# A change to a kernel

A Trainium2 kernel in raw Bass. Each change is traced through the code before it is run; then its result is given, and at the end why.

## The inputs

From the reference program:

~~~python
kernel_name = 'mk_vit_tower_d1_tok_img768_r4_dd4955'
~~~

The reference program's inputs, by name, type and shape:

~~~text
x: float32 [64, 3, 112, 112]
L0_tok_ln_gamma: float32 [3840]
L0_tok_ln_beta: float32 [3840]
L0_tok_W: float32 [3840, 192]
L0_tok_b: float32 [192]
L0_attn_w_attn: float32 [192, 576]
L0_attn_b_attn: float32 [576]
L0_attn_w_proj: float32 [192, 192]
L0_attn_b_proj: float32 [192]
L0_ffn_Ws: float32 [192, 8]
L0_ffn_bs: float32 [8]
L0_ffn_W1: float32 [8, 192, 768]
L0_ffn_b1: float32 [8, 768]
L0_ffn_W2: float32 [8, 768, 192]
L0_ffn_b2: float32 [8, 192]
~~~

## The kernel

This version passes the check below. Parts that the changes do not touch are left out, as marked.

~~~python
from collections import namedtuple
from contextlib import ExitStack
import concourse.bass as bass
from concourse import mybir
from concourse.alu_op_type import AluOpType as ALU
F32 = mybir.dt.float32
BF16 = mybir.dt.bfloat16
I32 = mybir.dt.int32
U32 = mybir.dt.uint32
ACT = mybir.ActivationFunctionType
AX = mybir.AxisListType.X
IMAGES, CH, SIDE, PATCH = 64, 3, 112, 16
GRID = SIDE // PATCH
SEQ = GRID * GRID
TOKENS = IMAGES * SEQ
DIM = 192
HALF = DIM // 2
HEADS, DH = 12, 16
GROUPS, HG = 2, 6
EXPERTS, FFN = 8, 768
SHIFTS = 5
PATCH_DIM = PATCH * PATCH * SHIFTS * CH
LN_EPS = 1e-5
PAIRS = IMAGES // 2
SLOT = 64
PAIR_TOKENS = 2 * SEQ
SPAN = SEQ + SLOT
BLOCKS = -(-TOKENS // 128)
LAST_ROWS = TOKENS - (BLOCKS - 1) * 128
CHUNKS = 8
MULTIPLICITIES = (5, 4, 3, 1)
TILE = 128
TILES = (TOKENS + EXPERTS * (TILE - 1)) // TILE
FT = FFN // 128
FH = FT // 2
ROW = 2 * DIM
VALUES = 5
INDEX, PROB = slice(0, 2), slice(2, 5)
EARLY = PAIRS - 4
SKIP = 8192
Step = namedtuple("Step", "n half par quad ring")
def window():
    pixels = []
    for r in range(-1, PATCH + 1):
        for q in range(-1, PATCH + 1):
            if 0 <= r < PATCH or 0 <= q < PATCH:
                m = sum(0 <= r + dr < PATCH and 0 <= q + dq < PATCH
                        for dr, dq in ((0, 0), (0, 1), (0, -1), (1, 0), (-1, 0)))
                pixels += [(m, r, q, c) for c in range(CH)]
    place, multiplicity, base = {}, [], 0
    for m in MULTIPLICITIES:
# ... lines 52 to 56 left out
        base += rows
    return place, multiplicity
WINDOW, MULTIPLICITY = window()
KROWS = len(MULTIPLICITY)
SHIFTED = sum(m > 1 for m in MULTIPLICITY)
LOAD_ROWS = 128
LOAD_SHIFTED = -(-SHIFTED // 16) * 16
_at = 0
def _columns(n):
    global _at
    _at += n
    return slice(_at - n, _at)
C_IDENT = _columns(128)
C_IOTA = _columns(128)
C_BEFORE = _columns(128)
C_HEADS = _columns(HG)
C_FIRST = _columns(EXPERTS)
C_PAIR = _columns(PAIRS)
C_MEAN = _columns(1)
C_VALID = _columns(1)
C_JUNK = _columns(1)
C_TOKEN = _columns(1)
C_PICK = _columns(1)
C_POWER = _columns(1)
C_EPS = _columns(1)
C_WIDTH = _at
def at_least(eng, sem, value):
    if not isinstance(value, int) or value > 0:
        eng.wait_ge(sem, value)
FIRST_BLOCK = Step(0, 0, 0, 0, 0)
def is_first(step):
    return isinstance(step.n, int) and step.n == 0
def fixed_steps(i, count):
    def at(k):
        n = i + k
        return Step(n, n // 2, n % 2, n // 4, n % 4) if 0 <= n < count else None
    return at
def moving_steps(j, u):
    def at(k):
        c = 5 + u + k
        return Step(j * 4 + c, j * 2 + c // 2, c % 2, j + c // 4, c % 4)
    return at
def blocks_loop(eng, body):
    trips = (BLOCKS - 8) // 4
    for i in range(-3, 5):
        body(fixed_steps(i, BLOCKS))
    with eng.Fori(0, trips) as j:
        for u in range(4):
            body(moving_steps(j, u))
    for i in range(5 + 4 * trips, BLOCKS - 1):
        body(fixed_steps(i, BLOCKS))
def pairs_loop(eng, body, block_body, blocks_first=False):
    for i in range(-1, 5):
        steps = [(body, fixed_steps(i, PAIRS))]
        if 0 <= i < 4:
            steps.insert(0 if blocks_first else 1, (block_body, fixed_steps(BLOCKS - 1 + i, BLOCKS)))
        for step, at in steps:
            step(at)
    with eng.Fori(0, (PAIRS - 8) // 4) as j:
        for u in range(4):
            body(moving_steps(j, u))
    for i in range(PAIRS - 3, PAIRS + 3):
        body(fixed_steps(i, PAIRS))
def tiles_loop(eng, body):
    for i in range(-2, 5):
        body(fixed_steps(i, TILES))
    with eng.Fori(0, (TILES - 8) // 4) as j:
        for u in range(4):
            body(moving_steps(j, u))
    for i in range(TILES - 3, TILES + 1):
        body(fixed_steps(i, TILES))
def build(nc, consts, xcol, wtok, gamma_beta, tok_b, wqkv, wproj, wrouter, w1, b1, w2, b2, out):
    assert PAIRS % 4 == 0 and TILES % 4 == 0
    with ExitStack() as ctx:
        def sb(name, shape, dt=F32):
            return ctx.enter_context(nc.sbuf_tensor(name, shape, dt))
        def bank(name):
            return ctx.enter_context(nc.psum_tensor(name, [128, 512], F32))
        def sem(name):
            return ctx.enter_context(nc.semaphore(name))
        h0_dram = nc.dram_tensor("token_h0", [TOKENS, DIM], F32, kind="Internal").ap()
        rows_dram = nc.dram_tensor("token_rows", [TOKENS, ROW], F32, kind="Internal").ap()
        out_rows = out.rearrange("b s d -> (b s) d")
        cst = sb("cst", [128, C_WIDTH])
        ident = cst[:, C_IDENT]
        gb = sb("gb", [KROWS, 2, CHUNKS, SHIFTS])
        gam, bet = gb[:, 0], gb[:, 1]
        tokb = sb("tokb", [1, DIM])
        ones = sb("ones", [128, 128])
        weff = sb("weff", [KROWS, CHUNKS, DIM + 1])
        c1 = sb("c1", [128, DIM])
        c0 = sb("c0", [128, DIM])
        wqkv_sb = sb("wqkv_sb", [HALF + 1, 2, 3 * DIM])
        wproj_sb = sb("wproj_sb", [HALF + 1, 2, DIM])
        wrouter_sb = sb("wrouter_sb", [HALF + 1, 2, EXPERTS])
        w2_sb = sb("w2_sb", [128, EXPERTS, FT, DIM])
        wt_in = w2_sb[:].rearrange("k e f d -> k (e f) d")[:, 0:CHUNKS * SHIFTS, :]\
# ... lines 154 to 185 left out
        logits = sb("logits", [128, PAIRS, EXPERTS])
        qk_ps, v_ps, s0_ps, s1_ps, pt0_ps, pt1_ps, o_ps, t3_ps = (
            bank(n) for n in ("qk_ps", "v_ps", "s0_ps", "s1_ps", "pt0_ps", "pt1_ps", "o_ps", "t3_ps"))
        s_ps, pt_ps = (s0_ps, s1_ps), (pt0_ps, pt1_ps)
        pj_ps = o_ps[:, 256:256 + DIM]
        lg_ps = t3_ps[:, 256:256 + EXPERTS]
        y_ps, t1_ps, c1_ps, c0_ps = (pt0_ps, pt1_ps, v_ps, o_ps), t3_ps, s0_ps, s1_ps
        r_mx = sb("r_mx", [128, PAIRS])
        r_sh = sb("r_sh", [128, PAIRS, EXPERTS])
# ... lines 195 to 240 left out
        g = [sb(f"g{i}", [128, ROW]) for i in range(4)]
        gT = sb("gT", [128, 2, 128])
        hT = [sb(f"hT{i}", [128, FT, TILE]) for i in range(2)]
        yb = sb("yb", [128, DIM])
        g_at = [sb(f"g_at{i}", [128, 1], U32) for i in range(4)]
        s_at = [sb(f"s_at{i}", [128, 1], U32) for i in range(2)]
        res = [sb(f"res{i}", [128, DIM]) for i in range(2)]
        consts_in, gb_in, wq_in, w2_in = sem("consts_in"), sem("gb_in"), sem("wq_in"), sem("w2_in")
        b1_in = sem("b1_in")
        wt_in_sem = [sem(f"wt_in{c}") for c in range(CHUNKS)]
# ... lines 251 to 281 left out
        g_in = [sem(f"g_in{i}") for i in range(4)]
        gt_mm, gT_done, up_mm, gelu_done, down_mm = (
            sem("gt_mm"), sem("gT_done"), sem("up_mm"), sem("gelu_done"), sem("down_mm"))
        yb_done, res_done = sem("yb_done"), sem("res_done")
        g_at_done, s_at_done = sem("g_at_done"), sem("s_at_done")
        res_out = [sem(f"res_out{i}") for i in range(2)]
        waited = [sem("waited_dve"), sem("waited_pool")]
        def apart(eng):
            eng.sem_inc(waited[0 if eng is nc.vector else 1], 1)
        def tile_values(eng, values, ready):
            for n in range(0, PAIRS, 8):
                for v in range(values.start, values.stop):
                    ins = eng.tensor_tensor(tile_v[:, n:n + 8, v, :], tile_oh[:, n:n + 8, :],
                                            vals[:, n:n + 8, v].unsqueeze(2).to_broadcast([128, 8, TILES]), ALU.mult)
                ins.then_inc(ready, 1)
        block = ctx.enter_context(nc.Block())
        @block.sync
        def _(sp):
            sp.dma_start(gb[:], gamma_beta).then_inc(gb_in, 16)
            for c in range(CHUNKS):
                sp.dma_start(wt_in[:, c, 0], wtok[:, c, 0]).then_inc(wt_in_sem[c], 16)
                sp.dma_start(wt_in[0:LOAD_SHIFTED, c, 1:], wtok[0:LOAD_SHIFTED, c, 1:]).then_inc(wt_in_sem[c], 16)
            def load_x(b):
                at_least(sp, tok_mm, b.n - 3)
                at_least(sp, sq_done, b.n - 3)
                src = xcol[bass.ds(b.n, 1)].rearrange("a k c t -> (a k) c t")
                sp.dma_start(x_in_mem[b.ring], src).then_inc(x_in[b.ring], 16)
            def store_embedding(b):
                sp.wait_ge(hb_done, b.n + 1)
                rows = LAST_ROWS if isinstance(b.n, int) and b.n == BLOCKS - 1 else 128
                sp.dma_start(h0_dram[bass.ds(b.n * 128, rows), :], hb[b.par][0:rows, :]).then_inc(hb_out[b.par], 16)
            def block_body(block):
                if b := block(3):
                    load_x(b)
                if b := block(-1):
                    store_embedding(b)
            blocks_loop(sp, block_body)
            def load_second_layer(p):
                if isinstance(p.n, int) and p.n == 0:
                    sp.wait_ge(c0_half_mm, 1)
                    sp.wait_ge(centred, CHUNKS)
                    sp.dma_start(b2_sb[:], b2.unsqueeze(0).to_broadcast([128, EXPERTS, DIM])).then_inc(w2_in, 16)
                    sp.dma_start(b1_sb[:], b1).then_inc(b1_in, 16)
                width = EXPERTS * FT * DIM // PAIRS
                part = bass.ds(p.n * width, width)
                sp.dma_start(w2_sb[:].rearrange("k e f d -> k (e f d)")[:, part],
                             w2.rearrange("k e f d -> k (e f d)")[:, part]).then_inc(w2_in, 16)
            def load_embedding(p):
                if isinstance(p.n, int) and p.n == 0:
                    for i in range(2):
                        sp.wait_ge(hb_out[i], 16 * ((BLOCKS + 1 - i) // 2))
                at_least(sp, h1_done, p.n - 3)
                for a in range(2):
                    sp.dma_start(h0[p.ring][a * SLOT:a * SLOT + SEQ, :],
                                 h0_dram[bass.ds(p.n * PAIR_TOKENS + a * SEQ, SEQ), :]).then_inc(h0_in[p.ring], 16)
            def store_rows(p):
                sp.wait_ge(xn2_done, p.n + 1)
                for a in range(2):
                    sp.dma_start(rows_dram[bass.ds(p.n * PAIR_TOKENS + a * SEQ, SEQ), :],
                                 row[p.par][a * SLOT:a * SLOT + SEQ, :]).then_inc(row_out[p.par], 16)
            def body(pair):
                if p := pair(-1):
                    load_embedding(p)
                if p := pair(0):
                    load_second_layer(p)
                if p := pair(-3):
                    store_rows(p)
            pairs_loop(sp, body, block_body, blocks_first=True)
            sp.wait_ge(eid_done, 1)
            def tile_body(tile):
                if t := tile(2):
                    at_least(sp, up_mm, 2 * (t.n - 1))
                    e = sp.value_load(eid[0:1, bass.ds(t.n, 1)], min_val=0, max_val=EXPERTS - 1)
                    sp.dma_start(w1s[t.par], w1[bass.ds(e, 1)].rearrange("e k f -> (e k) f"))\
                        .then_inc(w1_in[t.par], 16)
            tiles_loop(sp, tile_body)
            for i in range(2):
                sp.wait_ge(row_out[i], 32 * (PAIRS // 2))
                sp.wait_ge(res_out[i], 16 * (TILES // 2))
        @block.tensor
        def _(pe):
            def sum_beta(first):
                for s in range(SHIFTS):
                    for i in range(2):
                        c = first + i
                        if s == 0:
                            pe.wait_ge(wt_in_sem[c], 32)
                        rows = KROWS if s == 0 else SHIFTED
                        mm = pe.matmul(c0_ps[i * 64:(i + 1) * 64, 0:DIM],
                                       bet[0:rows, c, s:s + 1].to_broadcast([rows, 64]), wt_in[0:rows, c, s, :],
                                       start=(first == 0 and s == 0), stop=(first == CHUNKS - 2 and s == SHIFTS - 1))
                return mm
            pe.wait_ge(init_done, 1)
            pe.wait_ge(gb_in, 16)
            for c in range(CHUNKS):
                if c % 2 == 0 and c < CHUNKS - 2:
                    sum_beta(c)
                pe.wait_ge(weff_step, 2 * (SHIFTS - 1) * (c // 2 + 1) - 1 + c % 2)
# ... lines 380 to 383 left out
            def fold_beta():
                pe.wait_ge(c0_half_sb, 1)
                pe.wait_ge(consts_in, 32)
                pe.matmul(c0_ps[:, 256:256 + DIM], cst[:, C_PICK].to_broadcast([128, 128]), c0_half[:, :],
                          start=True, stop=False)
                pe.matmul(c0_ps[:, 256:256 + DIM], ones[0:1, :], tokb[:, :], start=False, stop=True).then_inc(c0_mm, 1)
            def tokens(b):
                pe.wait_ge(x_in[b.ring], 16 * (b.quad + 1))
                at_least(pe, hb_done, b.n - 3)
                y = y_ps[b.ring]
                for c in range(CHUNKS):
                    if isinstance(b.n, int) and b.n == 0:
                        pe.wait_ge(centred, c + 1)
                    pe.matmul(y[:, 0:DIM + 1], xt[b.ring][:, c, :], weff[:, c, :],
                              start=(c == 0), stop=(c == CHUNKS - 1))
                pe.wait_ge(sqr_done, b.n + 1)
                pe.matmul(y[:, DIM + 1:DIM + 2], sqr[b.par][:, :], cst[0:KROWS, C_MEAN],
                          start=True, stop=True).then_inc(tok_mm, 1)
            def turn(src, dst, n, ready, done):
                pe.wait_ge(ready, n + 1)
                for k in range(2):
                    mm = pe.transpose(dst[0:HALF, k * 128:(k + 1) * 128],
                                      src[:, k * HALF:(k + 1) * HALF], ident)
                mm.then_inc(done, 1)
            def block_body(block):
                if b := block(0):
                    tokens(b)
                    if isinstance(b.n, int) and b.n == 0:
                        fold_beta()
                if b := block(-3):
                    at_least(pe, xnT_done, b.n)
                    if isinstance(b.n, int) and b.n == BLOCKS - 1:
                        pe.wait_ge(lg_done, 1)
                    turn(xn[b.par], t1_ps, b.n, xn_done, t1_mm)
            blocks_loop(pe, block_body)
            def project_qk(p):
                pe.wait_ge(xp_done, p.n + 1)
                at_least(pe, qk_sb, p.n)
                for m in range(2 * GROUPS):
                    for k in range(2):
                        kr = HALF + 1 - k
                        mm = pe.matmul(qk_ps[0:HALF, m * PAIR_TOKENS:(m + 1) * PAIR_TOKENS],
                                       wqkv_sb[0:kr, k, m * HALF:(m + 1) * HALF], xp[p.par][0:kr, k, 0:PAIR_TOKENS],
                                       start=(k == 0), stop=(k == 1))
                mm.then_inc(qk_mm, 1)
            def project_v(p, a):
                if a == 0:
                    if isinstance(p.n, int) and p.n == 0:
                        pe.wait_ge(hb_done, BLOCKS - 2)
                    at_least(pe, v_sb, p.n)
                for odd in range(2):
                    w = slice(2 * DIM + odd * HALF, 2 * DIM + (odd + 1) * HALF)
                    for k in range(2):
                        kr = HALF + 1 - k
                        mm = pe.matmul(v_ps[odd * SLOT:(odd + 1) * SLOT, a * HALF:(a + 1) * HALF],
                                       xp[p.par][0:kr, k, a * SEQ:a * SEQ + SLOT], wqkv_sb[0:kr, k, w],
                                       start=(k == 0), stop=(k == 1))
                if a == 1:
                    mm.then_inc(v_mm, 1)
            def scores(p):
                pe.wait_ge(km_done, p.n + 1)
                for gr in range(GROUPS):
                    at_least(pe, ssub, 2 * p.n - 1 + gr)
                    for a in range(2):
                        mm = pe.matmul(s_ps[gr][a * SLOT:(a + 1) * SLOT, 0:HG * SEQ],
                                       qk[p.par][:, 2 * gr, a * SEQ:a * SEQ + SLOT],
                                       km[:, gr, a].rearrange("k h t -> k (h t)"), start=True, stop=True)
                    mm.then_inc(s_mm, 1)
            def turn_probs(p):
                for gr in range(GROUPS):
                    pe.wait_ge(p_done, 2 * p.n + 1 + gr)
                    at_least(pe, pt_sb, 2 * p.n - 1 + gr)
                    for i in range(HG // 2):
                        hp = gr * (HG // 2) + i
                        mm = pe.transpose(pt_ps[gr][:, i * 128:(i + 1) * 128],
                                          pr[:, 2 * hp:2 * hp + 2, :].rearrange("p h t -> p (h t)"), ident)
                    mm.then_inc(pt_mm, 1)
            def mix(p):
                pe.wait_ge(v_sb, p.n + 1)
                at_least(pe, h1_done, p.n)
                for hp in range(HG):
                    if hp % (HG // 2) == 0:
                        pe.wait_ge(pt_sb, 2 * p.n + 1 + hp // (HG // 2))
                    row0, half = hp % 3 * 2 * DH, hp // 3
                    for a in range(2):
                        at = half * 128 + a * SLOT
                        mm = pe.matmul(o_ps[row0:row0 + 2 * DH, at:at + SEQ], vb[p.ring][:, a, hp, :],
                                       prT[:, hp, a * SLOT:a * SLOT + SEQ], start=True, stop=True)
                mm.then_inc(pv_mm, 1)
            def project(p):
                pe.wait_ge(oT_done, p.n + 1)
                for k in range(2):
                    kr = HALF + 1 - k
                    mm = pe.matmul(pj_ps, oT[0:kr, k, :], wproj_sb[0:kr, k, :],
                                   start=(k == 0), stop=(k == 1))
                mm.then_inc(pj_mm, 1)
            def router(p):
                pe.wait_ge(x2T_done, p.n + 1)
                for k in range(2):
                    kr = HALF + 1 - k
                    mm = pe.matmul(lg_ps, x2T[0:kr, k, :], wrouter_sb[0:kr, k, :],
                                   start=(k == 0), stop=(k == 1))
                mm.then_inc(lg_mm, 1)
            def body(pair):
                if p := pair(0):
                    if isinstance(p.n, int) and p.n == 0:
                        pe.wait_ge(wq_in, 16 * 3)
                    project_qk(p)
                if p := pair(-1):
                    scores(p)
                if p := pair(-2):
                    if isinstance(p.n, int) and p.n == 0:
                        pe.wait_ge(hb_done, BLOCKS)
                    turn_probs(p)
                if p := pair(0):
                    project_v(p, 0)
                if p := pair(-2):
                    mix(p)
                if p := pair(-3):
                    if isinstance(p.n, int) and p.n < 2:
                        pe.wait_ge(xnT_done, BLOCKS - 1 + p.n)
                    at_least(pe, lg_done, p.n)
                    turn(row[p.par], t3_ps, p.n, xn2_done, t3_mm)
                if p := pair(0):
                    project_v(p, 1)
                if p := pair(-2):
                    project(p)
                if p := pair(-3):
                    router(p)
# ... lines 513 to 518 left out
            def place(values, dst, ready, done):
                for n in range(PAIRS):
                    if n % 8 == 0:
                        pe.wait_ge(slots_ready, n // 8 + 1)
                        pe.wait_ge(ready, n // 8 + 1)
                    mm = pe.matmul(dst[:, 0:TILES * (values.stop - values.start)], slot_oh[:, n, :],
                                   tile_v[:, n, values, :].rearrange("p v t -> p (v t)"),
                                   start=(n == 0), stop=(n == PAIRS - 1))
                mm.then_inc(done, 1)
# ... lines 528 to 531 left out
            def turn_rows(t):
                pe.wait_ge(g_in[t.ring], 16 * (t.quad + 1))
                at_least(pe, gT_done, t.n)
                pe.transpose(t3_ps[:, 0:128], g[t.ring][:, 0:128], ident)
                pe.transpose(t3_ps[0:DIM - 128, 128:256], g[t.ring][:, 128:DIM], ident).then_inc(gt_mm, 1)
            def up(t):
                pe.wait_ge(gT_done, t.n + 1)
                if isinstance(t.n, int) and t.n == 1:
                    pe.wait_ge(prob_read, 1)
                pe.wait_ge(w1_in[t.par], 16 * (t.half + 1))
                for hb in range(2):
                    at_least(pe, gelu_done, 2 * (t.n - 2) + 1 + hb)
                    for i in range(FH):
                        f = hb * FH + i
                        pe.matmul(h_ps[t.par][hb][:, i * TILE:(i + 1) * TILE], w1s[t.par][:, f * 128:(f + 1) * 128],
                                  gT[:, 0, :], start=(i == 0), stop=False, skip_group_check=True)
                for i in range(FH):
                    for hb in range(2):
                        r = slice(hb * 64, hb * 64 + 64)
                        mm = pe.matmul(h_ps[t.par][hb][:, i * TILE:(i + 1) * TILE],
                                       w1s[t.par][r, FFN + i * 128:FFN + (i + 1) * 128], gT[r, 1, :],
                                       start=False, stop=True, skip_group_check=True)
                        if i == FH - 1:
                            mm.then_inc(up_mm, 1)
            def down(t):
                e = pe.value_load(eid[0:1, bass.ds(t.n, 1)], min_val=0, max_val=EXPERTS - 1)
                at_least(pe, yb_done, t.n - 1)
                for f in range(FT):
                    if f % FH == 0:
                        pe.wait_ge(gelu_done, 2 * t.n + 1 + f // FH)
                    mm = pe.matmul(out_ps[t.par][:, 0:DIM], hT[t.par][:, f, :],
                                   w2_sb[:, bass.ds(e, 1), f, :].rearrange("p e d -> p (e d)"),
                                   start=(f == 0), stop=(f == FT - 1))
                mm.then_inc(down_mm, 1)
            def tile_body(tile):
                if t := tile(0):
                    up(t)
                    if isinstance(t.n, int) and t.n == 0:
                        place(PROB, v_ps, prob_ready, prob_placed)
                if t := tile(1):
                    turn_rows(t)
                if t := tile(-1):
                    down(t)
            pe.wait_ge(eid_done, 1)
            tiles_loop(pe, tile_body)
        @block.scalar
        def _(act):
            act.dma_start(tokb[:], tok_b.rearrange("(a d) -> a d", a=1)).then_inc(consts_in, 16)
            act.wait_ge(gb_in, 16)
            for c in range(CHUNKS):
                if c == 1:
                    act.dma_start(cst[:], consts).then_inc(consts_in, 16)
                act.wait_ge(wt_in_sem[c], 32)
                act.activation(weff[:, c, 0:DIM], wt_in[0:KROWS, c, 0, :], ACT.Copy, scale=gam[:, c, 0:1])\
                    .then_inc(weff_first, 1)
            def square(b):
                act.wait_ge(x_in[b.ring], 16 * (b.quad + 1))
                at_least(act, sqr_done, b.n - 1)
                act.activation(sq[b.par][:], xt[b.ring], ACT.Square).then_inc(sq_done, 1)
            square(FIRST_BLOCK)
            act.wait_ge(c0_half_mm, 1)
            act.copy(c0_half[:], c0_ps[:, 0:DIM]).then_inc(c0_half_sb, 1)
            act.dma_start(wqkv_sb[:], wqkv).then_inc(wq_in, 16)
            act.dma_start(wproj_sb[:], wproj).then_inc(wq_in, 16)
            act.dma_start(wrouter_sb[:], wrouter).then_inc(wq_in, 16)
            def copy_block(b):
                act.wait_ge(t1_mm, b.n + 1)
                act.copy(xnT[:, :, bass.ds(b.n * 128, 128)],
                         t1_ps[0:HALF, 0:256].rearrange("k (a t) -> k a t", a=2)).then_inc(xnT_done, 1)
            def copy_pair(p):
                act.wait_ge(xnT_done, min(BLOCKS, (p.n * PAIR_TOKENS + SPAN - 1) // 128 + 1)
                            if isinstance(p.n, int) else BLOCKS)
                at_least(act, v_mm, p.n - 1)
                act.copy(xp[p.par][0:HALF, :, :], xnT[:, :, bass.ds(p.n * PAIR_TOKENS, SPAN)]).then_inc(xp_done, 1)
            def copy_turned(dst, src, ready, used, n, done):
                act.wait_ge(ready, n + 1)
                at_least(act, used, n)
                act.copy(dst[0:HALF, :, :].rearrange("k a t -> k (a t)"), src[0:HALF, 0:256]).then_inc(done, 1)
            def exps(p, gr):
                act.wait_ge(ssub, 2 * p.n + 1 + gr)
                at_least(act, p_done, 2 * p.n - 1 + gr)
                act.activation(ex[:, gr], ss[:, gr], ACT.Exp, scale=float(DH) ** -0.5).then_inc(exp_done, 1)
            def copy_qk(p):
                act.wait_ge(qk_mm, p.n + 1)
                at_least(act, s_mm, 2 * p.n - 2)
                at_least(act, km_done, p.n - 1)
                act.copy(qk[p.par][:, :, 0:PAIR_TOKENS],
                         qk_ps[0:HALF, 0:4 * PAIR_TOKENS].rearrange("k (m t) -> k m t", m=4)).then_inc(qk_sb, 1)
            def copy_probs(p):
                at_least(act, pv_mm, p.n)
                for gr in range(GROUPS):
                    act.wait_ge(pt_mm, 2 * p.n + 1 + gr)
                    act.copy(prT[:, gr * 3:gr * 3 + 3, :].rearrange("p h s -> p (h s)"),
                             pt_ps[gr][:, 0:384]).then_inc(pt_sb, 1)
            def copy_mixed(p):
                act.wait_ge(pv_mm, p.n + 1)
                at_least(act, pj_mm, p.n)
                def tokens_of(x):
                    return x.rearrange("k (h a t) -> k h a t", h=2, a=2)[:, :, :, 0:SEQ]
                act.copy(tokens_of(oT[0:HALF, :, :].rearrange("k h t -> k (h t)")), tokens_of(o_ps[0:HALF, 0:256]))\
                    .then_inc(oT_done, 1)
            act.wait_ge(init_done, 1)
            def block_body(block):
                if (b := block(2)) and not is_first(b):
                    square(b)
                if b := block(-3):
                    copy_block(b)
            blocks_loop(act, block_body)
            def body(pair):
                if p := pair(0):
                    copy_qk(p)
                if p := pair(-2):
                    copy_probs(p)
                if p := pair(-1):
                    exps(p, 0)
                if p := pair(-2):
                    copy_mixed(p)
                if p := pair(-3):
                    copy_turned(x2T, t3_ps, t3_mm, lg_mm, p.n, x2T_done)
                if p := pair(-1):
                    exps(p, 1)
                if p := pair(1):
                    copy_pair(p)
            pairs_loop(act, body, block_body)
            act.wait_ge(r_exp, 2)
            act.activation(r_ex[:], r_sh[:], ACT.Exp).then_inc(r_exp, 1)
            def gelus(t):
                h_ps = ((s0_ps, s1_ps), (qk_ps, v_ps))
                e = act.value_load(eid[0:1, bass.ds(t.n, 1)], min_val=0, max_val=EXPERTS - 1)
                at_least(act, down_mm, t.n - 1)
                for hb in range(2):
                    act.wait_ge(up_mm, 2 * t.n + 1 + hb)
                    for i in range(FH):
                        f = hb * FH + i
                        ins = act.activation(hT[t.par][:, f, :], h_ps[t.par][hb][:, i * TILE:(i + 1) * TILE], ACT.Gelu,
                                             bias=b1_sb[:, bass.ds(e * FT + f, 1)])
                    ins.then_inc(gelu_done, 1)
            def copy_rows(t):
                act.wait_ge(gt_mm, t.n + 1)
                at_least(act, up_mm, 2 * t.n)
                act.copy(gT[:, 0, :], t3_ps[:, 0:128])
                for r in (slice(0, DIM - 128), slice(DIM - 128, 128)):
                    last = act.copy(gT[r, 1, :], t3_ps[0:DIM - 128, 128:256])
                last.then_inc(gT_done, 1)
            def tile_body(tile):
                if t := tile(0):
                    gelus(t)
                if t := tile(1):
                    copy_rows(t)
            act.wait_ge(eid_done, 1)
            act.wait_ge(b1_in, 16)
            tiles_loop(act, tile_body)
        @block.gpsimd
        def _(pool):
            for x in h0:
                x_zero = pool.memset(x[:], 0.0)
            x_zero.then_inc(h0_zero, 1)
            pool.wait_ge(init_done, 1)
            pool.wait_ge(consts_in, 32)
            def mask_k(p):
                pool.wait_ge(qk_sb, p.n + 1)
                at_least(pool, s_mm, 2 * p.n)
                heads = cst[0:HALF, C_HEADS].unsqueeze(2).to_broadcast([HALF, HG, SEQ])
                for gr in range(GROUPS):
                    for a in range(2):
                        k = qk[p.par][:, 2 * gr + 1, a * SEQ:(a + 1) * SEQ].unsqueeze(1).to_broadcast([HALF, HG, SEQ])
                        last = pool.tensor_tensor(km[:, gr, a], k, heads, ALU.mult)
                last.then_inc(km_done, 1)
            def divide(p):
                for gr in range(GROUPS):
                    pool.wait_ge(rden_done, 2 * p.n + 1 + gr)
                    at_least(pool, pt_mm, 2 * p.n - 1 + gr)
                    pool.tensor_tensor(pr[:, gr * HG:(gr + 1) * HG, 0:SEQ], ex[:, gr],
                                       rden[:, gr].unsqueeze(2).to_broadcast([128, HG, SEQ]), ALU.mult)\
                        .then_inc(p_done, 1)
            def inverse_deviation(mv, ve, rs, n, ready, ve_sem, done):
                pool.wait_ge(ready, n + 1)
                pool.tensor_tensor(ve[:], mv[:, 1:2], cst[:, C_EPS], ALU.add).then_inc(ve_sem, 1)
                pool.wait_ge(ve_sem, n + 1)
                pool.tensor_tensor(rs[:], ve[:], cst[:, C_POWER], ALU.pow).then_inc(done, 1)
            def token_deviation(p):
                pool.wait_ge(st_done, p.n + 1)
                pool.tensor_tensor(tok_m2[:], tok_st[:, 0:1], tok_st[:, 0:1], ALU.mult).then_inc(m2_done, 1)
                pool.wait_ge(m2_done, p.n + 1)
                pool.tensor_tensor(tok_var[:], tok_st[:, 1:2], tok_m2[:], ALU.subtract).then_inc(var_done, 1)
                pool.wait_ge(var_done, p.n + 1)
                pool.tensor_tensor(tok_rs[:], tok_var[:], cst[:, C_POWER], ALU.pow).then_inc(tok_rstd, 1)
            def block_body(block):
                if b := block(-1):
                    token_deviation(b)
                    inverse_deviation(mv1, ve1, rs1, b.n, mv1_done, ve1_done, rs1_done)
            blocks_loop(pool, block_body)
            def body(pair):
                if p := pair(-3):
                    inverse_deviation(mv2, ve2, rs2, p.n, mv2_done, ve2_done, rs2_done)
                if p := pair(0):
                    mask_k(p)
                if p := pair(-1):
                    divide(p)
# ... lines 731 to 736 left out
            def gather(t):
                at_least(pool, res_done, t.n - 3)
                apart(pool)
                pool.tensor_copy(g_at[t.ring][:], gather_at[:, bass.ds(t.n, 1)]).then_inc(g_at_done, 1)
                pool.wait_ge(g_at_done, t.n + 1)
                apart(pool)
                pool.indirect_dma_start(g[t.ring][:, :], None, rows_dram[:, :],
                                        bass.IndirectOffsetOnAxis(ap=g_at[t.ring][:, 0:1], axis=0))\
                    .then_inc(g_in[t.ring], 16)
            def scatter(t):
                pool.wait_ge(res_done, t.n + 1)
                at_least(pool, res_out[t.par], t.half * 16)
                apart(pool)
                pool.tensor_copy(s_at[t.par][:], scatter_at[:, bass.ds(t.n, 1)]).then_inc(s_at_done, 1)
                pool.wait_ge(s_at_done, t.n + 1)
                apart(pool)
                pool.indirect_dma_start(out_rows, bass.IndirectOffsetOnAxis(ap=s_at[t.par][:, 0:1], axis=0),
                                        res[t.par][:, :], None, bounds_check=TOKENS - 1, oob_is_err=False)\
                    .then_inc(res_out[t.par], 16)
            def tile_body(tile):
                if t := tile(3):
                    gather(t)
                if t := tile(-1):
                    scatter(t)
            gather(Step(0, 0, 0, 0, 0))
            tiles_loop(pool, tile_body)
        @block.vector
        def _(dve):
            dve.memset(ones[:], 1.0)
# ... lines 766 to 773 left out
            for v in vb:
                dve.memset(v[0:SLOT, :, :, DH:2 * DH], 0.0)
                last = dve.memset(v[SLOT:128, :, :, 0:DH], 0.0)
            last.then_inc(init_done, 1)
            dve.wait_ge(gb_in, 16)
            step = 0
# ... lines 780 to 793 left out
            def sum_squares(b):
                dve.wait_ge(sq_done, b.n + 1)
                at_least(dve, tok_mm, b.n - 1)
                dve.tensor_reduce(sqr[b.par][:, :], sq[b.par][:].rearrange("k c t -> k t c"), AX, ALU.add).then_inc(sqr_done, 1)
# ... lines 798 to 804 left out
            def shift_scores(p, gr):
                dve.wait_ge(s_mm, 2 * p.n + 1 + gr)
                v = s_ps[gr][:, 0:HG * SEQ].rearrange("p (h t) -> p h t", h=HG)
                dve.tensor_reduce(smx[:, gr], v, AX, ALU.max).then_inc(smax, 1)
                dve.wait_ge(smax, 2 * p.n + 1 + gr)
                at_least(dve, exp_done, 2 * p.n - 1 + gr)
                dve.tensor_tensor(ss[:, gr], v, smx[:, gr].unsqueeze(2).to_broadcast([128, HG, SEQ]),
                                  ALU.subtract).then_inc(ssub, 1)
            def sum_exps(p, gr):
                dve.wait_ge(exp_done, 2 * p.n + 1 + gr)
                dve.tensor_reduce(den[:, gr], ex[:, gr], AX, ALU.add).then_inc(den_done, 1)
                dve.wait_ge(den_done, 2 * p.n + 1 + gr)
                at_least(dve, p_done, 2 * p.n - 1 + gr)
                dve.reciprocal(rden[:, gr], den[:, gr]).then_inc(rden_done, 1)
            def copy_logits(p):
                dve.wait_ge(lg_mm, p.n + 1)
                dve.tensor_copy(logits[:, bass.ds(p.n, 1), :].rearrange("p a e -> p (a e)"),
                                lg_ps).then_inc(lg_done, 1)
            def copy_v(p):
                dve.wait_ge(v_mm, p.n + 1)
                at_least(dve, pv_mm, p.n - 3)
                v = v_ps[:, 0:DIM].rearrange("p (a h d) -> p a h d", a=2, h=HG)
                dve.tensor_copy(vb[p.ring][0:SLOT, :, :, 0:DH], v[0:SLOT])
                dve.tensor_copy(vb[p.ring][SLOT:128, :, :, DH:2 * DH], v[SLOT:128])\
                    .then_inc(v_sb, 1)
            def statistics(p, src, bn, mv, src_done, bn_sem, mv_sem):
                dve.wait_ge(src_done, p.n + 1)
                dve.bn_stats(bn[:], src).then_inc(bn_sem, 1)
                dve.wait_ge(bn_sem, p.n + 1)
                apart(dve)
                dve.bn_aggr(mv[:], bn[:]).then_inc(mv_sem, 1)
            def add_residual(p):
                dve.wait_ge(pj_mm, p.n + 1)
                dve.wait_ge(h0_in[p.ring], 32 * (p.quad + 1))
                at_least(dve, row_out[p.par], p.half * 32)
                at_least(dve, t3_mm, p.n - 1)
                dve.tensor_tensor(row[p.par][:, DIM:ROW], pj_ps, h0[p.ring][:], ALU.add).then_inc(h1_done, 1)
                statistics(p, row[p.par][:, DIM:ROW], bn2, mv2, h1_done, bn2_done, mv2_done)
            def second_norm(p):
                dve.wait_ge(mv2_done, p.n + 1)
                dve.wait_ge(rs2_done, p.n + 1)
                dve.tensor_scalar(row[p.par][:, 0:DIM], row[p.par][:, DIM:ROW], mv2[:, 0:1], rs2[:, 0:1],
                                  ALU.subtract, ALU.mult).then_inc(xn2_done, 1)
            def token_statistics(b):
                dve.wait_ge(tok_mm, b.n + 1)
                y = y_ps[b.ring]
                dve.tensor_copy(tok_st[:, 0:1], y[:, DIM:DIM + 1])
                dve.tensor_scalar(tok_st[:, 1:2], y[:, DIM + 1:DIM + 2], LN_EPS, None, ALU.add).then_inc(st_done, 1)
            def embed(b):
                if isinstance(b.n, int) and b.n == 0:
                    dve.wait_ge(c0_mm, 1)
                    dve.tensor_copy(c0[:], c0_ps[:, 256:256 + DIM]).then_inc(c0_sb, 1)
                    dve.wait_ge(c0_sb, 1)
                dve.wait_ge(tok_rstd, b.n + 1)
                at_least(dve, hb_out[b.par], b.half * 16)
                dve.scalar_tensor_tensor(out=hb[b.par][:], in0=y_ps[b.ring][:, 0:DIM], scalar=tok_rs[:, 0:1], in1=c0[:],
                                         op0=ALU.mult, op1=ALU.add).then_inc(hb_done, 1)
                statistics(b, hb[b.par][:], bn1, mv1, hb_done, bn1_done, mv1_done)
            def first_norm(b):
                dve.wait_ge(mv1_done, b.n + 1)
                at_least(dve, t1_mm, b.n - 1)
                dve.wait_ge(rs1_done, b.n + 1)
                dve.tensor_scalar(xn[b.par][:], hb[b.par][:], mv1[:, 0:1], rs1[:, 0:1],
                                  ALU.subtract, ALU.mult).then_inc(xn_done, 1)
            def block_body(block):
                if b := block(-1):
                    token_statistics(b)
                if (b := block(1)) and not is_first(b):
                    sum_squares(b)
                if b := block(-2):
                    first_norm(b)
                if b := block(-1):
                    embed(b)
            blocks_loop(dve, block_body)
# ... lines 879 to 883 left out
            def issue(ins):
                done[0] += 1
                ins.then_inc(r_step, 1)
            def need(step):
                dve.wait_ge(r_step, step)
            def step_(ins):
                issue(ins)
                need(done[0])
            def first_choices(n0, n1):
                pairs = slice(n0, n1)
                def over(x):
                    return x.unsqueeze(2).to_broadcast([128, n1 - n0, EXPERTS])
                dve.wait_ge(lg_done, n1)
                step_(dve.tensor_reduce(r_mx[:, pairs], logits[:, pairs], AX, ALU.max))
                dve.tensor_tensor(r_sh[:, pairs], logits[:, pairs], over(r_mx[:, pairs]), ALU.subtract).then_inc(r_exp, 1)
                step_(dve.tensor_tensor(r_eq[:, pairs], logits[:, pairs], over(r_mx[:, pairs]), ALU.is_equal))
                step_(dve.tensor_tensor(r_w[:, pairs], r_eq[:, pairs],
                                        cst[:, C_FIRST].unsqueeze(1).to_broadcast([128, n1 - n0, EXPERTS]), ALU.mult))
                step_(dve.tensor_reduce(r_wm[:, pairs], r_w[:, pairs], AX, ALU.max))
                dve.tensor_tensor(r_ohb[:, pairs], r_w[:, pairs], over(r_wm[:, pairs]), ALU.is_equal).then_inc(r_counts, 1)
            def body(pair):
                if p := pair(-3):
                    add_residual(p)
                if p := pair(-1):
                    shift_scores(p, 0)
                if p := pair(-3):
                    second_norm(p)
                    if isinstance(p.n, int) and p.n == PAIRS - 2:
                        first_choices(0, EARLY)
                if p := pair(-1):
                    shift_scores(p, 1)
                    sum_exps(p, 0)
                if p := pair(0):
                    copy_v(p)
                if p := pair(-1):
                    sum_exps(p, 1)
                if p := pair(-3):
                    copy_logits(p)
# ... lines 922 to 938 left out
            issue(dve.tensor_tensor(r_start[:], r_end[:], r_nt[:], ALU.subtract))
            issue(dve.tensor_tensor(r_ends[:], r_end[:].unsqueeze(1).to_broadcast([128, TILES, EXPERTS]),
                                    cst[:, C_IOTA][:, 0:TILES].unsqueeze(2).to_broadcast([128, TILES, EXPERTS]),
                                    ALU.is_le))
            need(done[0] - 1)
# ... lines 944 to 947 left out
            need(done[0] - 1)
            issue(dve.tensor_tensor(r_off2[:], r_off[:], r_base[:].unsqueeze(1).to_broadcast([128, PAIRS, EXPERTS]),
                                    ALU.add))
            need(done[0] - 1)
# ... lines 952 to 959 left out
            step_(dve.scalar_tensor_tensor(out=r_div[:], in0=r_divi[:], scalar=1.0,
                                           in1=cst[:, C_JUNK].to_broadcast([128, PAIRS]),
                                           op0=ALU.mult, op1=ALU.add))
            dve.tensor_tensor(tile_oh[:], r_div[:].unsqueeze(2).to_broadcast([128, PAIRS, TILES]),
                              iota_b[:, 0:TILES].unsqueeze(1).to_broadcast([128, PAIRS, TILES]), ALU.is_equal)\
                .then_inc(places_done, 1)
            for n in range(0, PAIRS, 8):
                dve.tensor_tensor(slot_oh[:, n:n + 8, :], r_mod[:, n:n + 8].unsqueeze(2).to_broadcast([128, 8, 128]),
                                  iota_b[:].unsqueeze(1).to_broadcast([128, 8, 128]), ALU.is_equal).then_inc(slots_ready, 1)
            dve.wait_ge(index_placed, 1)
            step_(dve.tensor_copy(got[:, INDEX], o_ps[:, 0:2 * TILES].rearrange("p (v t) -> p v t", v=2)))
            dve.tensor_scalar(g_empty[:], got[:, 0], 0.0, float(SKIP), ALU.is_equal, ALU.mult)
            step_(dve.scalar_tensor_tensor(out=g_idx[:], in0=got[:, 1], scalar=float(PAIR_TOKENS), in1=got[:, 0],
                                           op0=ALU.mult, op1=ALU.add))
            dve.tensor_scalar(gather_at[:], g_idx[:], -1.0, 0.0, ALU.add, ALU.max)
            dve.scalar_tensor_tensor(out=scatter_at[:], in0=g_idx[:], scalar=-1.0, in1=g_empty[:],
                                     op0=ALU.add, op1=ALU.add).then_inc(idx_done, 1)
            dve.wait_ge(r_exp, 3)
            step_(dve.tensor_reduce(r_den[:], r_ex[:], AX, ALU.add))
            step_(dve.reciprocal(r_prob[:], r_den[:]))
            step_(dve.tensor_copy(vals[:, :, 2], r_prob[:]))
            step_(dve.tensor_tensor(r_res[:], r_prob[:], vals[:, :, 2], ALU.subtract))
            step_(dve.tensor_copy(vals[:, :, 3], r_res[:]))
            step_(dve.tensor_tensor(r_res2[:], r_res[:], vals[:, :, 3], ALU.subtract))
            step_(dve.tensor_copy(vals[:, :, 4], r_res2[:]))
            tile_values(dve, PROB, prob_ready)
            dve.wait_ge(prob_placed, 1)
            dve.tensor_copy(got[:, PROB], v_ps[:, 0:3 * TILES].rearrange("p (v t) -> p v t", v=3)).then_inc(prob_read, 1)
            dve.wait_ge(prob_read, 1)
            step_(dve.tensor_tensor(g_p12[:], got[:, 2], got[:, 3], ALU.add))
            step_(dve.tensor_tensor(prob[:], g_p12[:], got[:, 4], ALU.add))
            out_ps = (pt0_ps, pt1_ps)
            dve.wait_ge(w2_in, 16 * (PAIRS + 1))
            def tile_body(tile):
                if t := tile(-1):
                    e = dve.value_load(eid[0:1, bass.ds(t.n, 1)], min_val=0, max_val=EXPERTS - 1)
                    dve.wait_ge(down_mm, t.n + 1)
                    at_least(dve, res_done, t.n)
                    dve.tensor_tensor(yb[:], out_ps[t.par][:, 0:DIM],
                                      b2_sb[:, bass.ds(e, 1), :].rearrange("p e d -> p (e d)"), ALU.add).then_inc(yb_done, 1)
                    dve.wait_ge(yb_done, t.n + 1)
                    at_least(dve, res_out[t.par], t.half * 16)
                    dve.scalar_tensor_tensor(out=res[t.par][:], in0=yb[:], scalar=prob[:, bass.ds(t.n, 1)],
                                             in1=g[t.ring][:, DIM:ROW], op0=ALU.mult, op1=ALU.add).then_inc(res_done, 1)
            tiles_loop(dve, tile_body)
def constants():
    import numpy as np
    c = np.zeros((128, C_WIDTH), np.float32)
    p = np.arange(128)
    c[:, C_IDENT] = np.eye(128)
    c[:, C_IOTA] = p[None, :]
    c[:, C_BEFORE] = np.where((p[:, None] >= p[None, :]) & (p % SLOT < SEQ)[:, None], -1, 0)
    c[:, C_HEADS] = p[:, None] // DH == np.arange(HG)[None, :]
    c[:, C_FIRST] = EXPERTS - np.arange(EXPERTS)[None, :]
    c[:, C_PAIR] = np.arange(PAIRS)[None, :]
    c[:KROWS, C_MEAN] = np.asarray(MULTIPLICITY, np.float64)[:, None] / PATCH_DIM
    c[:, C_VALID] = (p % SLOT < SEQ)[:, None]
    c[:, C_JUNK] = (p % SLOT >= SEQ)[:, None] * 64.0
# ... lines 1018 to 1020 left out
    c[:, C_EPS] = LN_EPS
    return c
def lay_out(inputs):
    import numpy as np
    a = {k: np.asarray(v) for k, v in inputs.items()}
    x = a["x"]
    f32 = x.dtype
    padded = np.zeros((IMAGES, CH, SIDE + 2, SIDE + 2), f32)
    padded[:, :, 1:-1, 1:-1] = x
    tokens = np.zeros((LOAD_ROWS, CHUNKS, BLOCKS * 128), f32)
    for (r, q, c), (chunk, k) in WINDOW.items():
        v = padded[:, c, r + 1:r + 1 + SIDE:PATCH, q + 1:q + 1 + SIDE:PATCH]
        tokens[k, chunk, :TOKENS] = v[:, :GRID, :GRID].reshape(-1)
    xcol = tokens.reshape(LOAD_ROWS, CHUNKS, BLOCKS, 128).transpose(2, 0, 1, 3)
    moves = ((0, 0), (0, -1), (0, 1), (-1, 0), (1, 0))
    w = a["L0_tok_W"].reshape(PATCH, PATCH, SHIFTS, CH, DIM)
    gb = np.stack([a[n].reshape(PATCH, PATCH, SHIFTS, CH) for n in ("L0_tok_ln_gamma", "L0_tok_ln_beta")])
    wtok = np.zeros((LOAD_ROWS, CHUNKS, SHIFTS, DIM), f32)
    gamma_beta = np.zeros((KROWS, 2, CHUNKS, SHIFTS), f32)
    for (r, q, c), (chunk, k) in WINDOW.items():
        at = 0
        for s, (dr, dq) in enumerate(moves):
            ph, pw = r - dr, q - dq
            if 0 <= ph < PATCH and 0 <= pw < PATCH:
                wtok[k, chunk, at] = w[ph, pw, s, c]
                gamma_beta[k, :, chunk, at] = gb[:, ph, pw, s, c]
                at += 1
    def halves(weight, bias):
        m = np.zeros((HALF + 1, 2, weight.shape[1]), f32)
        m[:HALF] = weight.reshape(2, HALF, -1).transpose(1, 0, 2)
        m[HALF, 0] = bias
        return m
    def qkv_order(m):
        q, k, v = m[..., :DIM], m[..., DIM:2 * DIM], m[..., 2 * DIM:]
        v = v.reshape(v.shape[:-1] + (HG, 2, DH)).swapaxes(-3, -2).reshape(v.shape)
        return np.concatenate([q[..., :HALF], k[..., :HALF], q[..., HALF:], k[..., HALF:], v], axis=-1)
    w1 = a["L0_ffn_W1"]
    return {
        "consts": constants(),
        "xcol": xcol,
        "wtok": wtok,
        "gamma_beta": gamma_beta,
        "tok_b": a["L0_tok_b"],
        "wqkv": halves(qkv_order(a["L0_attn_w_attn"]), qkv_order(a["L0_attn_b_attn"])),
        "wproj": halves(a["L0_attn_w_proj"], a["L0_attn_b_proj"]),
        "wrouter": halves(a["L0_ffn_Ws"], a["L0_ffn_bs"]),
        "w1": np.concatenate([w1[:, 0:128], np.concatenate([w1[:, 128:, 0:FFN // 2], w1[:, 128:, FFN // 2:]], axis=1)], axis=2),
        "b1": np.ascontiguousarray(a["L0_ffn_b1"].reshape(EXPERTS * FT, 128).T),
        "w2": np.ascontiguousarray(a["L0_ffn_W2"].reshape(EXPERTS, FT, 128, DIM).transpose(2, 0, 1, 3)),
        "b2": a["L0_ffn_b2"],
    }
def kernel(**inputs):
    import numpy as np
    import concourse.bacc as bacc
    from concourse.bass_utils import run_bass_kernel_spmd
    nc = bacc.Bacc("TRN2", target_bir_lowering=False, num_devices=1)
    arrays = {k: np.ascontiguousarray(v) for k, v in lay_out(inputs).items()}
    args = [nc.dram_tensor(k, v.shape, mybir.dt.from_np(v.dtype), kind="ExternalInput").ap()
            for k, v in arrays.items()]
    out = nc.dram_tensor("out", (IMAGES, SEQ, DIM), F32, kind="ExternalOutput").ap()
    build(nc, *args, out)
    r = run_bass_kernel_spmd(nc, [arrays], core_ids=[0])
    return r.results[0]["out"]
~~~

## The check

Each version is built for the chip and then run in the instruction-level simulator with its race detector on. The run must end, and the outputs must be finite and agree with the reference within bounds. A version can fail by a data race, a semaphore race, a deadlock, NaN or inf, wrong values, a read of memory that it has not written, or a refusal by the build. The simulator fills memory that was never written with NaN and refuses most reads of bytes that still belong to an earlier tile.

## Change 1, to the kernel above

~~~diff
--- before.py
+++ after.py
@@ -125,7 +125,7 @@
             body(moving_steps(j, u))
     for i in range(TILES - 3, TILES + 1):
         body(fixed_steps(i, TILES))
-def build(nc, consts, xcol, wtok, gamma_beta, tok_b, wqkv, wproj, wrouter, w1, b1, w2, b2, out):
+def build(nc, consts, xcol, wtok, gamma_beta, tok_b, wqkv, bqkv, wproj, bproj, wrouter, brouter, w1, b1, w2, b2, out):
     assert PAIRS % 4 == 0 and TILES % 4 == 0
     with ExitStack() as ctx:
         def sb(name, shape, dt=F32):
@@ -310,9 +310,15 @@
                 sp.wait_ge(hb_done, b.n + 1)
                 rows = LAST_ROWS if isinstance(b.n, int) and b.n == BLOCKS - 1 else 128
                 sp.dma_start(h0_dram[bass.ds(b.n * 128, rows), :], hb[b.par][0:rows, :]).then_inc(hb_out[b.par], 16)
+            def load_first_layer():
+                for tile, weight, bias in ((wqkv_sb, wqkv, bqkv), (wproj_sb, wproj, bproj), (wrouter_sb, wrouter, brouter)):
+                    sp.dma_start(tile[0:HALF], weight).then_inc(wq_in, 16)
+                    sp.dma_start(tile[HALF:HALF + 1, 0, :], bias.unsqueeze(0)).then_inc(wq_in, 16)
             def block_body(block):
                 if b := block(3):
                     load_x(b)
+                if (b := block(0)) and is_first(b):
+                    load_first_layer()
                 if b := block(-1):
                     store_embedding(b)
             blocks_loop(sp, block_body)
@@ -487,7 +493,7 @@
             def body(pair):
                 if p := pair(0):
                     if isinstance(p.n, int) and p.n == 0:
-                        pe.wait_ge(wq_in, 16 * 3)
+                        pe.wait_ge(wq_in, 16 * 6)
                     project_qk(p)
                 if p := pair(-1):
                     scores(p)
@@ -591,9 +597,6 @@
             square(FIRST_BLOCK)
             act.wait_ge(c0_half_mm, 1)
             act.copy(c0_half[:], c0_ps[:, 0:DIM]).then_inc(c0_half_sb, 1)
-            act.dma_start(wqkv_sb[:], wqkv).then_inc(wq_in, 16)
-            act.dma_start(wproj_sb[:], wproj).then_inc(wq_in, 16)
-            act.dma_start(wrouter_sb[:], wrouter).then_inc(wq_in, 16)
             def copy_block(b):
                 act.wait_ge(t1_mm, b.n + 1)
                 act.copy(xnT[:, :, bass.ds(b.n * 128, 128)],
@@ -666,18 +669,9 @@
                         ins = act.activation(hT[t.par][:, f, :], h_ps[t.par][hb][:, i * TILE:(i + 1) * TILE], ACT.Gelu,
                                              bias=b1_sb[:, bass.ds(e * FT + f, 1)])
                     ins.then_inc(gelu_done, 1)
-            def copy_rows(t):
-                act.wait_ge(gt_mm, t.n + 1)
-                at_least(act, up_mm, 2 * t.n)
-                act.copy(gT[:, 0, :], t3_ps[:, 0:128])
-                for r in (slice(0, DIM - 128), slice(DIM - 128, 128)):
-                    last = act.copy(gT[r, 1, :], t3_ps[0:DIM - 128, 128:256])
-                last.then_inc(gT_done, 1)
             def tile_body(tile):
                 if t := tile(0):
                     gelus(t)
-                if t := tile(1):
-                    copy_rows(t)
             act.wait_ge(eid_done, 1)
             act.wait_ge(b1_in, 16)
             tiles_loop(act, tile_body)
@@ -990,7 +984,16 @@
             step_(dve.tensor_tensor(prob[:], g_p12[:], got[:, 4], ALU.add))
             out_ps = (pt0_ps, pt1_ps)
             dve.wait_ge(w2_in, 16 * (PAIRS + 1))
+            def copy_rows(t):
+                dve.wait_ge(gt_mm, t.n + 1)
+                at_least(dve, up_mm, 2 * t.n)
+                dve.tensor_copy(gT[:, 0, :], t3_ps[:, 0:128])
+                for r in (slice(0, DIM - 128), slice(DIM - 128, 128)):
+                    last = dve.tensor_copy(gT[r, 1, :], t3_ps[0:DIM - 128, 128:256])
+                last.then_inc(gT_done, 1)
             def tile_body(tile):
+                if t := tile(1):
+                    copy_rows(t)
                 if t := tile(-1):
                     e = dve.value_load(eid[0:1, bass.ds(t.n, 1)], min_val=0, max_val=EXPERTS - 1)
                     dve.wait_ge(down_mm, t.n + 1)
@@ -1045,11 +1048,8 @@
                 wtok[k, chunk, at] = w[ph, pw, s, c]
                 gamma_beta[k, :, chunk, at] = gb[:, ph, pw, s, c]
                 at += 1
-    def halves(weight, bias):
-        m = np.zeros((HALF + 1, 2, weight.shape[1]), f32)
-        m[:HALF] = weight.reshape(2, HALF, -1).transpose(1, 0, 2)
-        m[HALF, 0] = bias
-        return m
+    def halves(weight):
+        return np.ascontiguousarray(weight.reshape(2, HALF, -1).transpose(1, 0, 2))
     def qkv_order(m):
         q, k, v = m[..., :DIM], m[..., DIM:2 * DIM], m[..., 2 * DIM:]
         v = v.reshape(v.shape[:-1] + (HG, 2, DH)).swapaxes(-3, -2).reshape(v.shape)
@@ -1061,9 +1061,12 @@
         "wtok": wtok,
         "gamma_beta": gamma_beta,
         "tok_b": a["L0_tok_b"],
-        "wqkv": halves(qkv_order(a["L0_attn_w_attn"]), qkv_order(a["L0_attn_b_attn"])),
-        "wproj": halves(a["L0_attn_w_proj"], a["L0_attn_b_proj"]),
-        "wrouter": halves(a["L0_ffn_Ws"], a["L0_ffn_bs"]),
+        "wqkv": halves(qkv_order(a["L0_attn_w_attn"])),
+        "bqkv": qkv_order(a["L0_attn_b_attn"]),
+        "wproj": halves(a["L0_attn_w_proj"]),
+        "bproj": a["L0_attn_b_proj"],
+        "wrouter": halves(a["L0_ffn_Ws"]),
+        "brouter": a["L0_ffn_bs"],
         "w1": np.concatenate([w1[:, 0:128], np.concatenate([w1[:, 128:, 0:FFN // 2], w1[:, 128:, FFN // 2:]], axis=1)], axis=2),
         "b1": np.ascontiguousarray(a["L0_ffn_b1"].reshape(EXPERTS * FT, 128).T),
         "w2": np.ascontiguousarray(a["L0_ffn_W2"].reshape(EXPERTS, FT, 128, DIM).transpose(2, 0, 1, 3)),
~~~

### Trace

1. The hunks, in order.
 - `build` gains `bqkv`, `bproj`, `brouter`.
 - SP gains `load_first_layer`: six DMAs into `wqkv_sb`, `wproj_sb`, `wrouter_sb`, each adding 16 to `wq_in`. It is issued in block trip 0.
 - The PE wait on `wq_in` goes from 48 to 96.
 - ACT loses its three weight DMAs.
 - ACT loses `copy_rows` (reads `t3_ps`, writes `gT`, waits on `gt_mm` and `up_mm`, increments `gT_done`).
 - DVE gains `copy_rows` as `tensor_copy`, called at `tile(1)` in its tile loop.
 - `halves` loses the bias row, and the host dictionary gains three bias arrays.

2. Arguments. `kernel` passes `*args` in dictionary order: wqkv, bqkv, wproj, bproj, wrouter, brouter, then w1. The new signature lists them in that order after `tok_b`, so every name receives its own array.

3. Shapes. `halves` returns [96, 2, N]. `tile[0:HALF]` of `wqkv_sb` is [96, 2, 576], which matches. The bias target `tile[HALF:HALF+1, 0, :]` is [1, 576], and `bias.unsqueeze(0)` is [1, 576]. For `wproj` N is 192 and for the router 8, with the same agreement. The last dimension is contiguous on both sides, and dtypes agree with no cast, so the DMA is plain.

4. Is any weight byte now read without having been written? Row 96 with k=1 was zero in the old array and is now not loaded. Readers use `kr = HALF + 1 - k`: k=0 reads rows 0 to 96, and k=1 reads rows 0 to 95. This holds in `project_qk`, `project_v`, `project` and `router`, so row 96 of the second half is never touched.

5. `wq_in` count. Three pairs give 6 x 16 = 96, and the sole printed wait asks for 96 at pair 0. Completion order among the six DMAs does not matter, because only the full total satisfies it. The later PE users of these weights follow that wait on the same queue.

6. Does SP reach `load_first_layer` in time? `blocks_loop` starts at i=-3. Trip -3 does `load_x(0)`, and trip 0 does `load_x(3)`, whose waits are `b.n - 3 = 0` and so are skipped. The load is issued then, before `store_embedding(0)` at trip 1, the first SP wait on `hb_done`. `is_first(b)` is true only for the fixed step n=0, so it is issued once. Nothing before it depends on `wq_in`.

7. Operands of the moved copies. `dve.tensor_copy(gT[:, 0, :], t3_ps[:, 0:128])` takes one PSUM input and writes SBUF fp32, which is legal for VectorE. The other two read partitions 0 to 63 and write partitions 0 to 63 and 64 to 127; both starts are quadrant multiples. Each has one input, so the Trainium skill's hang condition in the VectorE page, which needs two SBUF tensor inputs, is not met.

8. Handshake on `t3_ps` and `gT`. PE's `turn_rows(t)` waits `gT_done >= t.n`, then increments `gt_mm`. `copy_rows(t)` waits `gt_mm >= t.n + 1` and `up_mm >= 2 * t.n`, so `gT` is free of tile t-1's reads. Its third copy increments `gT_done`, and three copies on one FIFO queue end with that one. Can the first two copies still be in flight when it fires? The Trainium skill calls VectorE's queue strict FIFO and describes a drain between ops. The copies run in turn, and PE's access is gated by the last one.

9. Who now waits for the DVE's `gT_done`, and where on the DVE queue does it sit? The removed ACT block ran as soon as ACT reached its tile loop, after `eid_done` and `b1_in`. On DVE, `tiles_loop(dve, tile_body)` comes at the very end, after these lines:
 - `tile_values(dve, PROB, prob_ready)`
 - `dve.wait_ge(prob_placed, 1)`
 - the copy of `got[:, PROB]` incrementing `prob_read`
 - the two sums giving `prob`
 - `dve.wait_ge(w2_in, 16 * (PAIRS + 1))`

 So the first `copy_rows` lies behind a wait on `prob_placed`. Who increments `prob_placed`?

10. On PE, `place(PROB, v_ps, prob_ready, prob_placed)` is called in `tile_body` under `if t := tile(0)`, after `up(t)`, only for t.n=0. Tracing PE by hand from `tiles_loop`, i from -2:
 - i=-2: `tile(0)`, `tile(1)` and `tile(-1)` give n of -2, -1 and -3, all None.
 - i=-1: `tile(1)` gives n=0. `turn_rows(0)` waits `g_in[0] >= 16`, skips the `gT_done` wait since n=0, transposes, and raises `gt_mm` to 1.
 - i=0: `tile(0)` gives n=0. `up(0)` begins with `pe.wait_ge(gT_done, t.n + 1)`, that is `gT_done >= 1`. `place(PROB, ...)` comes only after `up(0)` on the same queue.

11. What makes `gT_done` reach 1? The printed incrementer is `last.then_inc(gT_done, 1)` in the DVE's `copy_rows(0)`, called at DVE trip i=-1, after `dve.wait_ge(prob_placed, 1)`. The cycle reads:
 - DVE waits for `prob_placed >= 1`;
 - that increment is on PE after `up(0)`;
 - `up(0)` waits for `gT_done >= 1`;
 - that increment is on DVE after the wait on `prob_placed`.

 Could another place supply either count? `prob_placed` is passed to `place` once in the printed text, in this tile body. The left-out PE lines 528 to 531 sit just before `turn_rows`; the printed call under t.n=0 is the one for PROB, and a second would overwrite the same placing. The DVE reaches the wait in every schedule: its earlier needs, `index_placed` and `r_exp`, come from PE and ACT work that precedes the tile loop.

12. Did the former placement avoid this? ACT's `copy_rows(0)` needed only `gt_mm >= 1`, with no dependence on `prob_placed`, so PE passed `up(0)`, placed the probabilities, and released the DVE. Moving the block removes that independence.

13. Downstream at the stall: ACT sits in `gelus(0)` on `up_mm >= 1`; Pool stops in `scatter(0)` on `res_done >= 1`; SP loads w1 for tiles 0 and 1, then waits on `up_mm >= 2` for tile 2. None can advance either semaphore.

14. Weighing. The weight and bias reload closes by shapes, `kr` and the 96 count. The `gT` handshake is sound by itself. No earlier fault was found among printed lines, and no operand looks refusable. The DVE and PE wait on each other at tile 0 on every schedule, so the run is forecast to stop in a deadlock.

Verdict before the run: it deadlocks (chance of passing: 2 in 100).

### Result

The version deadlocked.

~~~text
DeadlockException: Deadlock detected!
simulate(): machine quiescent with 8 timeline(s) still parked — deadlock:
  Core 0: DVE waits for PE, PE waits for DVE.
  The program has branches, so an instruction said to be still to come may never run.
  Core 0: DVE is stuck at I-5767 (TensorCopy, kernel.py:981): prob_placed (Sem188) is 0 and must be >= 1. PE I-1866 (Matmult, kernel.py:530) would add 1, but comes 48 instructions after I-1814, where PE is stuck.
  Core 0: PE is stuck at I-1814 (EventSemaphore, just before kernel.py:552): gT_done (Sem199) is 0 and must be >= 1. DVE I-5777 (TensorCopy, kernel.py:992) would add 1, but comes 6 instructions after I-5767, where DVE is stuck; 11 more instructions would add to it.
  Core 0: PL is stuck at I-4492 (EventSemaphore, just before kernel.py:734): res_done (Sem204) is 0 and must be >= 1. DVE I-5806 (TensorScalarPtr, kernel.py:1005) would add 1, but comes 20 instructions after I-5767, where DVE is stuck; 11 more instructions would add to it.
  Core 0: SP is stuck at I-451 (TensorLoad, kernel.py:360): up_mm (Sem200) is 0 and must be >= 2. PE I-1825 (Matmult, kernel.py:557) would add 1, but comes 11 instructions after I-1814, where PE is stuck; 23 more instructions would add to it.
  Core 0: ACT is stuck at I-6349 (FusedRegOps, just before kernel.py:669): up_mm (Sem200) is 0 and must be >= 1. PE I-1825 (Matmult, kernel.py:557) would add 1, but comes 11 instructions after I-1814, where PE is stuck; 23 more instructions would add to it.
~~~

## Trying a fix

Step 11 found this cycle: DVE parks on prob_placed (0, needs 1) and PE on gT_done (0, needs 1). Tile 0's `copy_rows` must precede the DVE wait; later tiles can stay in the loop. Moving PE's `place` instead would disturb more.

~~~diff
--- before.py
+++ after.py
@@ -978,4 +978,12 @@
             step_(dve.tensor_copy(vals[:, :, 4], r_res2[:]))
             tile_values(dve, PROB, prob_ready)
+            def copy_rows(t):
+                dve.wait_ge(gt_mm, t.n + 1)
+                at_least(dve, up_mm, 2 * t.n)
+                dve.tensor_copy(gT[:, 0, :], t3_ps[:, 0:128])
+                for r in (slice(0, DIM - 128), slice(DIM - 128, 128)):
+                    last = dve.tensor_copy(gT[r, 1, :], t3_ps[0:DIM - 128, 128:256])
+                last.then_inc(gT_done, 1)
+            copy_rows(FIRST_BLOCK)
             dve.wait_ge(prob_placed, 1)
             dve.tensor_copy(got[:, PROB], v_ps[:, 0:3 * TILES].rearrange("p (v t) -> p v t", v=3)).then_inc(prob_read, 1)
@@ -985,13 +993,6 @@
             out_ps = (pt0_ps, pt1_ps)
             dve.wait_ge(w2_in, 16 * (PAIRS + 1))
-            def copy_rows(t):
-                dve.wait_ge(gt_mm, t.n + 1)
-                at_least(dve, up_mm, 2 * t.n)
-                dve.tensor_copy(gT[:, 0, :], t3_ps[:, 0:128])
-                for r in (slice(0, DIM - 128), slice(DIM - 128, 128)):
-                    last = dve.tensor_copy(gT[r, 1, :], t3_ps[0:DIM - 128, 128:256])
-                last.then_inc(gT_done, 1)
             def tile_body(tile):
-                if t := tile(1):
+                if (t := tile(1)) and not is_first(t):
                     copy_rows(t)
                 if t := tile(-1):
~~~

Tile 0's copy needs only `gt_mm` at 1, which PE raises before `up(0)`. PE can then place the probabilities and release the DVE. The `is_first` guard keeps one `gT_done` increment per tile. In later trips `copy_rows(t)` needs `up(t - 1)` and `turn_rows(t)`, whose gather needs only `res_done` of `t - 3`, already produced. The remaining risk is a race in the tile phase that the deadlock hid; the same handshake makes that unlikely. Chance of passing: 91 in 100.

The patched version passed the check.

The run confirms that releasing tile 0's copy before the `prob_placed` wait cures the fault, and that the later `copy_rows` calls can stay in the DVE loop; the patched version was not run on a chip. It keeps all of the change and only moves tile 0's call ahead of the DVE's wait for the placed probabilities. That imposes no new order on the work, because PE places them after `up(0)`, which already waits for `gT_done`. The weight-load hunks were not tested alone.

## Why change 1 failed

The rule comes from the code's waits and the message: an engine that runs its stream in order must not wait for a count that its partner raises only after receiving a later signal of that same stream. In the kernel before the change, `copy_rows` ran on ACT, whose stream has no wait on `prob_placed`.

A chip would hang too (not run): the Trainium skill's page on debugging hangs lists an unsatisfiable set of semaphore waits as a cause.

The trace in hindsight. The forecast was right. Steps 9 to 11 decided it. Step 13 named the semaphores and counts that the message reports for Pool, SP and ACT.

One detail of step 13 is false: Pool does not stop in `scatter(0)`. At trip i=1 Pool's `tile_body` calls `gather` for tile 4 before `scatter(0)`, and `at_least(pool, res_done, t.n - 3)` there already asks for a count of 1. The forecast does not depend on this.

Step 11 partly rests on left-out lines: it argues that no hidden PE or DVE code supplies either count. The message bears this out by naming the printed PE and DVE increments as those still to come. Step 8 leans on the drain for its three copies; those write separate parts of `gT`, and the last one's increment gates PE. The patched version keeps the six weight DMAs, the 96 count and the DVE copies, so the simulator accepts what steps 3 to 8 closed.

To carry over. When a block that raises a semaphore moves to another engine's stream, list the waits that now precede its first call there, and check that none needs, directly or through other engines, an increment that comes only after the block's signal.
